# A change to a kernel

A Trainium2 kernel in raw Bass. Each change is traced through the code before it is run; then its result is given, and at the end why.

## The inputs

From the reference program:

~~~python
kernel_name = 'mk_conv_preact_d4_conv_nchw128_4a3cc7'
~~~

The reference program's inputs, by name, type and shape:

~~~text
x: float32 [8, 128, 64, 64]
L0_conv_conv_w: float32 [64, 64, 3, 3]
L0_conv_conv_b: float32 [64]
L0_conv_expand_w: float32 [64, 128]
L0_conv_concat_w: float32 [128, 64]
L0_conv_concat_b: float32 [64]
L0_conv_ln_g: float32 [64]
L0_conv_ln_b: float32 [64]
L0_conv_in_w: float32 [64, 256]
L0_conv_in_b: float32 [256]
L0_conv_conv1d_w: float32 [3, 128]
L0_conv_conv1d_b: float32 [128]
L0_conv_xproj_w: float32 [128, 36]
L0_conv_dt_w: float32 [4, 128]
L0_conv_dt_b: float32 [128]
L0_conv_A_log: float32 [128, 16]
L0_conv_D_ssm: float32 [128]
L0_conv_out_w: float32 [128, 64]
L0_conv_out_b: float32 [64]
L1_conv_w_down: float32 [128, 128, 9]
L1_conv_w_up: float32 [128, 128, 9]
L1_conv_w_right: float32 [128, 128, 9]
L1_conv_w_left: float32 [128, 128, 9]
L2_conv_w1: float32 [128, 128, 5, 1]
L2_conv_w3: float32 [128, 1, 3, 1]
L2_conv_w4: float32 [128, 3, 1, 8]
L3_conv_offset_w: float32 [27, 128, 3, 3]
L3_conv_offset_b: float32 [27]
L3_conv_dcn_w: float32 [128, 128, 3, 3]
L3_conv_dcn_b: float32 [128]
L3_conv_gamma: float32 [128]
L3_conv_beta: float32 [128]
~~~

## The kernel

This version passes the check below. Parts that the changes do not touch are left out, as marked.

~~~python
from contextlib import ExitStack
import concourse.bass as bass
import numpy as np
from concourse import mybir
F32 = mybir.dt.float32
F32R = mybir.dt.float32r
U32 = mybir.dt.uint32
ALU = mybir.AluOpType
ACT = mybir.ActivationFunctionType
AX_X = mybir.AxisListType.X
P = 128
B, H, W = 8, 64, 64
HW = H * W
CH = 512
NCH = HW // CH
ROWS = CH // W
HALF = 64
NS = 16
PADH, PADW = 3, 2
HP, WP = H + 2 * PADH, W + 2 * PADW
# ... lines 21 to 24 left out
def after(eng, sem, k, lag=0):
    eng.wait_ge(sem, k + (1 + CREDIT - lag))
def apart(eng, passed):
    eng.sem_inc(passed, 1)
def host_constants():
# ... lines 30 to 38 left out
    small = np.concatenate([ident, group_mean, mean64, centre, pick], axis=1)
# ... lines 40 to 45 left out
    return small, base.reshape(P, -1)
def group_norm_scales(nc, ctx_outer, G):
    with ExitStack() as ctx:
        tag = G.tag
        mv = ctx.enter_context(nc.sbuf_tensor(f"gn_mv{tag}", [P, B, 2], F32))
        moments = ctx.enter_context(nc.sbuf_tensor(f"gn_moments{tag}", [P, 2, B], F32))
        mean = ctx.enter_context(nc.sbuf_tensor(f"gn_mean{tag}", [P, 2, B], F32))
        var = ctx.enter_context(nc.sbuf_tensor(f"gn_var{tag}", [P, B], F32))
        ps = ctx.enter_context(nc.psum_tensor(f"gn_ps{tag}", [P, 2, B], F32))
# ... lines 55 to 57 left out
        with nc.Block() as block:
            @block.vector
            def _(dve):
                for b in range(B):
                    nc.vector.bn_aggr(mv[:, b, :], G.stats[:, b, :, :].rearrange("p c s -> p (c s)")).then_inc(s_step, 1)
                dve.wait_ge(s_step, S + B)
                nc.vector.tensor_copy(moments[:, 0, :], mv[:, :, 0]).then_inc(s_step, 1)
                nc.vector.tensor_tensor(var[:], mv[:, :, 0], mv[:, :, 0], ALU.mult).then_inc(s_step, 1)
                dve.wait_ge(s_step, S + B + 2)
                nc.vector.tensor_tensor(moments[:, 1, :], mv[:, :, 1], var[:], ALU.add).then_inc(s_step, 1)
                dve.wait_ge(s_ps, done + 1)
                nc.vector.tensor_copy(mean[:], ps[:]).then_inc(s_step, 1)
                dve.wait_ge(s_step, S + B + 4)
                nc.vector.tensor_tensor(var[:], mean[:, 0, :], mean[:, 0, :], ALU.mult).then_inc(s_step, 1)
                dve.wait_ge(s_step, S + B + 5)
                nc.vector.tensor_tensor(mean[:, 1, :], mean[:, 1, :], var[:], ALU.subtract).then_inc(s_step, 1)
                dve.wait_ge(s_std, done + 1)
                nc.vector.reciprocal(G.rstd[:], mv[:, :, 0]).then_inc(s_step, 1)
                dve.wait_ge(s_step, S + B + 7)
                nc.vector.scalar_tensor_tensor(G.shift[:], mean[:, 0, :], -1.0, G.rstd[:], ALU.mult, ALU.mult).then_inc(s_step, 1)
                dve.wait_ge(s_step, S + B + 8)
            @block.tensor
            def _(pe):
                pe.wait_ge(s_step, S + B + 3)
                nc.tensor.matmul(ps[:].rearrange("p a b -> p (a b)"), G.group_mean, moments[:].rearrange("p a b -> p (a b)"),
                                 start=True, stop=True).then_inc(s_ps, 1)
            @block.scalar
# ... lines 85 to 109 stand in the diff
    ON_POOL = (1, 2, 4, 5, 7)
    with ExitStack() as ctx:
        def sb(name, shape, dt=F32):
            return ctx.enter_context(nc.sbuf_tensor(name, shape, dt))
        def sem(name):
            return ctx.enter_context(nc.semaphore(name))
# ... lines 116 to 122 left out
        zero = sb("prop_zero", [P, NI, PAD])
        x1 = sb("prop_x1", [P, NB, HW])
        ps = [ctx.enter_context(nc.psum_tensor(f"prop_ps{s}", [P, 2, NI, W], F32)) for s in range(NG)]
        sums = [sb("prop_sum", [P, NI, W])] * NG
        s_zero, s_edge = sem("p_zero"), sem("p_edges_zero")
# ... lines 128 to 137 left out
        XV = G.X[:].rearrange("p b (h w) -> p b h w", h=H)
# ... lines 139 to 147 left out
        with nc.Block() as block:
            @block.sync
            def _(sp):
                sp.dma_start(raw[:], G.d[names[0]]).then_inc(s_raw, 16)
                for b in range(NB):
                    sp.dma_start(x1[:, b, :], x1_dram[:, b * HW:(b + 1) * HW]).then_inc(s_x1[b], 16)
                weights2.load(sp)
                for d in range(1, 4):
                    sp.wait_ge(s_wlo, d)
                    sp.dma_start(raw[:], G.d[names[d]]).then_inc(s_raw, 16)
                for b in range(NB, B):
                    who, n = adder(b - NB)
                    sp.wait_ge(s_add[who], n)
                    sp.dma_start(x1[:, b % NB, :], x1_dram[:, b * HW:(b + 1) * HW]).then_inc(s_x1[b % NB], 16)
            @block.gpsimd
            def _(pool):
                pool.memset(zero[:].rearrange("p a b -> p (a b)"), 0.0).then_inc(s_zero, 1)
                for d in range(4):
                    pool.wait_ge(s_whi, d + 1)
                    pool.tensor_tensor(w_lo[:, d % 2, :], raw[:], w_hi[:, d % 2, :].bitcast(F32), ALU.subtract).then_inc(s_wlo, 1)
                weights2.make(pool)
                for b in ON_POOL:
                    pool.wait_ge(s_new[b // NI], 4 * LINES)
                    pool.wait_ge(s_hi[b // NI], 4 * H)
                    pool.wait_ge(s_lo[b // NI], 4 * H)
                    pool.wait_ge(s_x1[b % NB], 16 * (b // NB + 1))
                    pool.tensor_tensor(G.X[:, b, :], G.X[:, b, :], x1[:, b % NB, :], ALU.add).then_inc(s_add[1], 1)
            @block.scalar
            def _(act):
                act.wait_ge(s_zero, 1)
                for line_part in hi + lo:
                    for side in (0, PAD + W):
                        act.activation(line_part[:, :, side:side + PAD], zero[:], ACT.Copy).then_inc(s_edge, 1)
# ... lines 181 to 189 left out
                for d in range(4):
                    for s in range(NG):
                        if d == 0:
                            for b in (NI * s, NI * s + 1):
                                act.activation(G.X[:, b, :], G.X[:, b, :], ACT.Identity, bias=G.shift[:, b:b + 1],
                                               scale=G.rstd[:, b:b + 1]).then_inc(s_norm[s], 1)
# ... lines 196 to 206 left out
            @block.tensor
            def _(pe):
                pe.wait_ge(s_edge, 8)
                for d in range(4):
                    pe.wait_ge(s_wlo, d + 1)
                    with pe.Fori(1, H) as t:
                        for s in range(NG):
                            pe.wait_ge(s_hi[s], t + H * d)
                            for k in range(TAPS):
                                pe.matmul(ps[s][:, 1, :, :], w_lo[:, d % 2, k * P:(k + 1) * P], hi[s][:, :, k:k + W],
                                          start=(k == 0), stop=False, skip_group_check=True)
                            pe.wait_ge(s_lo[s], t + H * d)
                            for k in range(TAPS):
                                mm = pe.matmul(ps[s][:], w_hi[:, d % 2, k * P:(k + 1) * P], parts[s][:, :, :, k:k + W],
                                               start=False, stop=(k == TAPS - 1), skip_group_check=True)
                            mm.then_inc(s_conv[s], 1)
            @block.vector
            def _(dve):
# ... lines 225 to 228 left out
                for d in range(4):
                    for s in range(NG):
                        if d == 0:
                            for b in (NI * s + 2, NI * s + 3):
                                dve.tensor_scalar(G.X[:, b, :], G.X[:, b, :], G.rstd[:, b:b + 1], G.shift[:, b:b + 1],
# ... lines 234 to 247 left out
                for b in range(B):
                    who, n = adder(b)
                    if not who:
                        dve.wait_ge(s_x1[b % NB], 16 * (b // NB + 1))
                        dve.tensor_tensor(G.X[:, b, :], G.X[:, b, :], x1[:, b % NB, :], ALU.add).then_inc(s_add[0], 1)
                    dve.wait_ge(s_add[who], n)
                    for c in range(NCH):
                        dve.bn_stats(G.stats[:, b, c, :], G.X[:, b, c * CH:(c + 1) * CH]).then_inc(s_stat, 1)
                dve.wait_ge(s_stat, B * NCH)
class Layer2Weights:
    def __init__(self, nc, G, outer, ctx):
        def sb(where, name, shape):
            return where.enter_context(nc.sbuf_tensor(name, shape, F32))
        self.G = G
        G.w7, G.edge, G.w4 = sb(outer, "l2_w7", [P, K7, P]), sb(outer, "l2_edge", [P, 4, P]), sb(outer, "l2_w4", [P, GT, P])
        self.w1, self.w3 = sb(ctx, "l2_w1", [P, K1, P]), sb(ctx, "l2_w3", [P, K3, P])
        self.w4g, self.tmp = sb(ctx, "l2_w4g", [P, GT, 8]), sb(ctx, "l2_tmp", [P, P])
        self.landed = ctx.enter_context(nc.semaphore("c_weights_landed"))
        self.made = ctx.enter_context(nc.semaphore("c_weights_made"))
    def load(self, sp):
        d = self.G.d
        sp.dma_start(self.w1[:], d["l2_w1"]).then_inc(self.landed, 16)
        sp.dma_start(self.w3[:].rearrange("p a o -> p (a o)"), d["l2_w3"].to_broadcast([P, K3 * P])).then_inc(self.landed, 16)
        sp.dma_start(self.w4g[:], d["l2_w4"]).then_inc(self.landed, 16)
    def make(self, pool):
        w7, edge, w4, w1, w3, tmp = self.G.w7, self.G.edge, self.G.w4, self.w1, self.w3, self.tmp
        pool.wait_ge(self.landed, 48)
        n = 0
        def done(ins):
            nonlocal n
            n += 1
            ins.then_inc(self.made, 1)
            pool.wait_ge(self.made, n)
# ... lines 281 to 288 left out
                    first = False
        for e, (a, b1) in enumerate([(0, 3), (0, 4), (2, 0), (2, 1)]):
            done(pool.tensor_tensor(tmp[:], w1[:, b1, :], w3[:, a, :], ALU.mult))
            done(pool.tensor_scalar(edge[:, e, :], tmp[:], -1.0, None, ALU.mult))
# ... lines 293 to 299 stand in the diff
        expand = sb("w_expand", [P, HALF])
        concat = sb("w_concat", [P, HALF])
        folded = sb("w_folded", [P, P])
        in_raw = sb("w_in_raw", [P, 2 * P])
        cols = sb("w_cols", [P, 16])
        xproj = sb("w_xproj", [P, 36])
        inw = sb("w_inw", [P, P])
        c1row = sb("w_c1row", [P, 3 * P])
# ... lines 308 to 314 stand in the diff
            @block.gpsimd
            def _(pool):
                for t in (T.pairs, T.low, T.direct, folded, in_raw, cols, T.bc, T.out, T.fin_b, T.dt_b):
                    flat = t[:] if len(t.shape) == 2 else t[:].rearrange("p a b -> p (a b)")
                    pool.memset(flat, 0.0).then_inc(s_zero, 1)
# ... lines 320 to 327 stand in the diff
                         (out_b[0:HALF, :], "out_b"), (d_ssm, "D_ssm"), (c1w, "conv1d_w"), (T.conv1d_b[:], "conv1d_b"),
                         (xproj[:], "xproj_w"), (xdt[:], "xproj_dtT"), (dtw[:], "dt_w"), (T.dt_b[:], "dt_b"),
                         (T.A[:], "A_log"), (T.out[:, 0:HALF], "out_w"), (T.in_b[:], "in_b"),
                         (T.fin_b[HALF:P, :], "conv_b"), (T.fin_b[0:HALF, :], "concat_b")]
                for dst, name in loads:
                    sp.dma_start(dst, G.d[name]).then_inc(s_ld, 16)
                sp.dma_start(T.pairs[HALF:P, :, HALF:P], G.d["conv_w"][:, 0:3, :]).then_inc(s_ld, 16)
                sp.dma_start(T.pairs[0:HALF, :, HALF:P], G.d["conv_w"][:, 3:6, :]).then_inc(s_ld, 16)
                for k in range(2):
# ... lines 337 to 346 stand in the diff
                pe.wait_ge(s_ld, 1000)
                pe.matmul(ps[0:HALF, 0, 0:HALF], concat[:], expand[:], start=True, stop=True).then_inc(s_mm, 1)
                pe.matmul(ps[0:HALF, 4, 0:HALF], expand[:], concat[:], start=True, stop=True).then_inc(s_mm, 1)
                pe.wait_ge(s_v, 2)
                pe.matmul(ps[:, 0, :], folded[:], G.centre, start=True, stop=True).then_inc(s_mm, 1)
                pe.matmul(ps[:, 4, 0:1], G.centre, concat_b, start=True, stop=True).then_inc(s_mm, 1)
                pe.wait_ge(s_v, 4)
                pe.matmul(ps[:, 0, :], xdt[:], dtw[:], start=True, stop=True).then_inc(s_mm, 1)
                for h in range(2):
                    pe.matmul(ps[:, 4, h:h + 1], in_raw[:, h * P:(h + 1) * P], ln_b, start=True, stop=True).then_inc(s_mm, 1)
# ... lines 357 to 365 stand in the diff
                dve.tensor_copy(T.direct[0:HALF, 0:HALF], ps[0:HALF, 4, 0:HALF]).then_inc(s_v, 1)
                dve.wait_ge(s_mm, 4)
                dve.tensor_copy(T.centred[:], ps[:, 0, :]).then_inc(s_v, 1)
                dve.tensor_copy(T.centred_b[:], ps[:, 4, 0:1]).then_inc(s_v, 1)
                dve.wait_ge(s_mm, 7)
                dve.tensor_copy(T.dt[:], ps[:, 0, :]).then_inc(s_v, 1)
                dve.tensor_tensor(T.in_b[:], T.in_b[:], ps[:, 4, 0:2], ALU.add).then_inc(s_v, 1)
                dve.tensor_scalar(inw[:], in_raw[:, 0:P], ln_g, None, ALU.mult).then_inc(s_v, 1)
                dve.tensor_scalar(T.inz[:], in_raw[:, P:2 * P], ln_g, None, ALU.mult).then_inc(s_v, 1)
                dve.wait_ge(s_v, 7)
                dve.scalar_tensor_tensor(T.scan_b[:, 0:1], c1w[:, 2:3], T.in_b[:, 0:1], T.conv1d_b[:], ALU.mult, ALU.add).then_inc(s_v, 1)
                dve.wait_ge(s_v, 9)
                dve.scalar_tensor_tensor(T.scan_b[:, 1:2], c1w[:, 1:2], T.in_b[:, 0:1], T.scan_b[:, 0:1], ALU.mult, ALU.add).then_inc(s_v, 1)
                dve.wait_ge(s_v, 10)
                dve.scalar_tensor_tensor(T.scan_b[:, 2:3], c1w[:, 0:1], T.in_b[:, 0:1], T.scan_b[:, 1:2], ALU.mult, ALU.add).then_inc(s_v, 1)
                for k in range(3):
                    dve.tensor_tensor(T.scan_in[:, k, :], inw[:], c1row[:, k * P:(k + 1) * P], ALU.mult).then_inc(s_v, 1)
                dve.tensor_scalar(T.D[:], d_ssm, 1.0, None, ALU.mult).then_inc(s_v, 1)
                for k in range(2):
                    dve.tensor_copy(T.bc[:, 32 * k:32 * k + NS], xproj[:, 4:4 + NS]).then_inc(s_v, 1)
# ... lines 386 to 394 stand in the diff
    NB = 4
    LEAD = 3
    KEEP = 2
    with ExitStack() as ctx:
        def sb(name, shape, dt=F32):
            return ctx.enter_context(nc.sbuf_tensor(name, shape, dt))
        class T:
            pass
        T.pairs, T.low = sb("m_pairs", [P, 3, P]), sb("m_low", [P, 2, P])
        T.direct, T.centred, T.dt, T.bc, T.out = (sb(f"m_{n}", [P, P]) for n in ("direct", "centred", "dt", "bc", "out"))
        T.inz = sb("m_inz", [P, P])
        T.scan_in = sb("m_scan_in", [P, 3, P])
        T.pick = sb("m_pick", [P, 32], F32R)
        T.A = sb("m_A", [P, NS])
        T.in_b = sb("m_in_b", [P, 2])
        T.scan_b = sb("m_scan_b", [P, 3])
        T.scale_hw, T.shift_hw = sb("m_scale_hw", [P, B]), sb("m_shift_hw", [P, B])
# ... lines 412 to 418 stand in the diff
        xnc = sb("m_xnc", [P, 4, CH])
        tc = sb("m_tc", [P, CH])
        sq = sb("m_sq", [P, CH])
        un = sb("m_un", [P, 2, 2 + CH])
# ... lines 423 to 426 left out
        res = sb("m_res", [P, 2, CH])
        xc = sb("m_xc", [P, 2, CH])
        dt = sb("m_dtv", [P, 2, CH])
        dtx = sb("m_dtx", [P, 2, CH])
# ... lines 431 to 436 stand in the diff
        dA, hc, h, Cb = slots(2, NDA), slots(3, NHC), slots(4, NS), slots(6, NS)
        pf = [ctx.enter_context(nc.psum_tensor(f"m_pf{i}", [P, CH], F32)) for i in range(2)]
        pB = ctx.enter_context(nc.psum_tensor("m_pB", [P, NB, CH], F32))
        pY = ctx.enter_context(nc.psum_tensor("m_pY", [P, CH], F32))
        pO = ctx.enter_context(nc.psum_tensor("m_pO", [P, CH], F32))
# ... lines 442 to 445 left out
        def sem(name):
            q = ctx.enter_context(nc.semaphore("m_" + name))
            credited.append(q)
            return q
        s.p1, s.sq, s.var, s.lnv, s.rstd, s.u = (sem(n) for n in ("p1", "sq", "var", "lnv", "rstd", "u"))
        s.halo, s.z, s.sz, s.cv, s.xc = (sem(n) for n in ("halo", "z", "sz", "cv", "xc"))
        s.dtp, s.bc, s.xb, s.abs, s.e, s.ln, s.blo = (sem(n) for n in ("dtp", "bc", "xb", "abs", "e", "ln", "blo"))
        s.one, s.r1, s.r2, s.r3, s.dt, s.dtx = (sem(n) for n in ("one_plus", "rest1", "rest2", "rest3", "dt", "dtx"))
        s.dterm, s.y, s.out, s.fin, s.add = (sem(n) for n in ("dterm", "y", "out", "fin", "add"))
        s.st = ctx.enter_context(nc.semaphore("m_stats"))
        s.B, s.dA, s.U, s.S, s.HC, s.sum = (sem(n) for n in ("B", "dA", "U", "S", "HC", "sum"))
        s.norm, s.xn, s.c_out = sem("norm"), sem("xn"), sem("c_out")
        s.border = sem("border")
        s.c_stored = sem("c_stored")
        s.C = [ctx.enter_context(nc.semaphore(f"m_C_landed{q}")) for q in range(4)]
        s.xa = [ctx.enter_context(nc.semaphore(f"m_xa_landed{i}")) for i in range(2)]
        s.xbl = [ctx.enter_context(nc.semaphore(f"m_xb_landed{i}")) for i in range(2)]
        s.res = [ctx.enter_context(nc.semaphore(f"m_res_landed{i}")) for i in range(2)]
        s.stored = ctx.enter_context(nc.semaphore("m_stored"))
        s.passed = ctx.enter_context(nc.semaphore("m_waits_passed"))
# ... lines 466 to 475 left out
        def front_pe(g, b, c, what):
            pe, par = nc.tensor, c % 2
            if what == "centre":
                after(pe, s.norm, g)
                after(pe, s.c_out, g, 1)
                pe.matmul(pf[0][:], T.centred[:], xnc[:, c % 4, :], start=True, stop=True).then_inc(s.p1, 1)
            if what == "variance":
                after(pe, s.sq, g)
                after(pe, s.xb, g, 1)
# ... lines 485 to 505 left out
        def front_act(g, b, c, what):
            act, par = nc.scalar, c % 2
            if what == "norm":
# ... lines 509 to 511 left out
                def tokens(part, first, last):
                    return act.activation(xnc[part, c % 4, first:last], xa[part, par, first:last], ACT.Identity,
                                          bias=G.shift[part, bass.ds(b, 1)], scale=G.rstd[part, bass.ds(b, 1)])
                if c == NCH - 1:
                    act.activation(xnc[HALF:P, c % 4, CH - W:CH], T.zero[HALF:P, 0:W], ACT.Copy)
# ... lines 517 to 520 left out
            if what == "halo":
                after(act, s.u, g, 1)
                after(act, s.cv, g, 2)
                act.activation(un[:, par, 0:2], T.zero[:, 0:2] if c == 0 else un[:, 1 - par, CH:CH + 2],
                               ACT.Copy).then_inc(s.halo, 1)
            if what == "pad":
# ... lines 527 to 529 left out
                def rows(part, first, last):
                    return act.activation(xn[part, par, first:last, 1:1 + W], xb[part, par, first:last, :], ACT.Identity,
                                          bias=T.shift_hw[part, bass.ds(b, 1)], scale=T.scale_hw[part, bass.ds(b, 1)])
                if c == 0:
                    act.activation(xn[HALF:P, par, 0, :], T.zero[HALF:P, :], ACT.Copy)
                    rows(slice(0, HALF), 0, ROWS)
                    rows(slice(HALF, P), 1, ROWS + 2).then_inc(s.xn, 1)
                elif c == NCH - 1:
                    act.activation(xn[HALF:P, par, ROWS + 1, :], T.zero[HALF:P, :], ACT.Copy)
                    rows(slice(0, P), 0, ROWS + 1).then_inc(s.xn, 1)
                else:
                    rows(slice(0, P), 0, ROWS + 2).then_inc(s.xn, 1)
# ... lines 542 to 546 left out
            if what == "deviation":
                after(act, s.var, g)
                act.activation(sq[:], pf[1][:], ACT.Ln, bias=G.eps5[:, 0:1]).then_inc(s.lnv, 1)
                after(act, s.lnv, g)
                act.activation(sq[:], sq[:], ACT.Exp, scale=-0.5).then_inc(s.rstd, 1)
# ... lines 552 to 564 left out
            if what == "dt argument":
# ... lines 566 to 569 left out
                act.activation(dt[:, par, :], pf[1][:], ACT.Relu, bias=T.dt_b[:, 0:1]).then_inc(s.xb, 1)
                after(act, s.abs, g)
                act.activation(ea[:], ea[:], ACT.Exp, scale=-1.0).then_inc(s.e, 1)
# ... lines 573 to 586 left out
        def front_pool(g, b, c, what):
            pool, par = nc.gpsimd, c % 2
            if what == "normalise":
                after(pool, s.rstd, g)
# ... lines 591 to 606 left out
            if what == "dt":
                after(pool, s.r3, g)
                after(pool, s.xb, g)
# ... lines 610 to 615 left out
        def program(eng, at, chunk, front, finish, before=lambda: None):
# ... lines 617 to 621 left out
            def image(b, last):
# ... lines 623 to 626 left out
                for c in range(NCH):
                    prev = place(c - 1) if c else (b * NCH - 1, b - 1, NCH - 1) if last else None
# ... lines 629 to 638 left out
        with nc.Block() as block:
            @block.sync
            def _(sp):
                def x_centre(g, b, c):
                    after(sp, s.norm, g, 2)
                    apart(sp, s.passed)
                    sp.dma_start(xa[0:HALF, c % 2, :], x_dram[bass.ds(b, 1), 0:HALF, c * CH:(c + 1) * CH]
                                 .rearrange("o p f -> p (o f)")).then_inc(s.xa[c % 2], 16)
                    n = CH - W * (c == NCH - 1)
                    sp.dma_start(xa[HALF:P, c % 2, 0:n], x_dram[bass.ds(b, 1), HALF:P, c * CH + W:c * CH + W + n]
                                 .rearrange("o p f -> p (o f)")).then_inc(s.xa[c % 2], 16)
                def x_hw(g, b, c):
                    after(sp, s.xn, g, 2)
                    top, bottom = int(c == 0), int(c == NCH - 1)
                    first, last = c * ROWS - 1 + top, (c + 1) * ROWS + 1 - bottom
                    apart(sp, s.passed)
                    sp.dma_start(xb[HALF:P, c % 2, top:ROWS + 2 - bottom, :].rearrange("p h w -> p (h w)"),
                                 x_dram[bass.ds(b, 1), HALF:P, first * W:last * W]
                                 .rearrange("o p f -> p (o f)")).then_inc(s.xbl[c % 2], 16)
                    sp.dma_start(xb[0:HALF, c % 2, 0:ROWS, :].rearrange("p h w -> p (h w)"),
                                 x_dram[bass.ds(b, 1), HALF:P, c * CH:(c + 1) * CH]
                                 .rearrange("o p f -> p (o f)")).then_inc(s.xbl[c % 2], 16)
                def residual(g, b, c):
                    sp.dma_start(res[:, c % 2, :], x_dram[bass.ds(b, 1), :, c * CH:(c + 1) * CH]
# ... lines 663 to 677 left out
                def reload(b):
                    apart(sp, s.passed)
                    sp.dma_start(G.X[:, bass.ds(b, 1), :].rearrange("p o f -> p (o f)"),
                                 x1_dram[:, bass.ds(b * HW, HW)]).then_inc(G.x_landed[b], 16)
                def image(b, first=False, reloading=False, last=False):
# ... lines 683 to 686 left out
                    for c in range(NCH):
# ... lines 688 to 696 left out
                        if reloading and c == 0:
                            sp.wait_ge(s.stored, 16 * g)
                            reload(b - 1)
                        if not (last and c == NCH - 1):
# ... lines 701 to 707 stand in the diff
                    x_hw(c, 0, c)
                spread_C(0, 0)
                image(0, first=True)
# ... lines 711 to 714 left out
                image(B - 1, last=True)
# ... lines 716 to 723 left out
                for b in range(B):
                    sp.wait_ge(G.x_landed[b], 32)
# ... lines 726 to 728 left out
            @block.tensor
            def _(pe):
# ... lines 731 to 745 left out
                def taps(g, c):
                    out = pO[:].rearrange("p (h w) -> p h w", w=W)
                    after(pe, s.fin, g, 1)
                    yield pe.matmul(pO[:], T.direct[:], xnc[:, c % 4, :], start=True, stop=False)
                    after(pe, s.xn, g)
                    for k in range(3):
                        yield pe.matmul(out, T.pairs[:, k, :], xn[:, c % 2, 0:ROWS, k:k + W], start=False, stop=False)
                    for k in range(2):
                        yield pe.matmul(out, T.low[:, k, :], xn[:, c % 2, 2:2 + ROWS, 2 * k:2 * k + W], start=False, stop=False)
                def chunk(g, b, c, prev, parts_ahead):
                    tap = taps(g, c)
                    for n in range(NS):
# ... lines 758 to 767 left out
                        for _ in range(CONV_AT.get(n, 0)):
# ... lines 769 to 771 left out
                    for k in LATE_SUM_AT.values():
                        sum_state(g, k)
                    project_out(g, c)
                pe.matmul(pY[:], G.ident, G.small[:, 0:CH], start=True, stop=True).then_inc(s.border, 1)
# ... lines 776 to 782 stand in the diff
                def result(g, b, c):
                    after(act, s.out, g)
                    after(act, s.add, g, 1)
                    act.activation(fin[:], pO[:], ACT.Relu, bias=T.fin_b[:, 0:1]).then_inc(s.fin, 1)
                def decay(g, n, par):
                    m = NS * g + n
                    if n == 0:
                        after(act, s.dt, g)
                    after(act, s.S, m, NDA)
                    act.activation(dA[:, n % NDA, :], dt[:, par, :], ACT.Exp, scale=T.A[:, n:n + 1]).then_inc(s.dA, 1)
                def chunk(g, b, c, prev, parts_ahead):
                    for n in range(NS):
                        if n < NS - LEAD:
                            decay(g, n + LEAD, c % 2)
                        else:
                            decay(g + 1, n + LEAD - NS, 1 - c % 2)
                        if n == 3:
                            direct_term(g, c)
                        if prev and n == 4:
                            result(*prev)
                        parts_ahead(n)
# ... lines 804 to 812 stand in the diff
                    if n % 4 == 0:
                        pool.wait_ge(s.C[n // 4], 16 * g + 16)
                    after(pool, s.sum, m, NHC)
                    pool.tensor_tensor(hc[:, n % NHC, :], h[:, n, :], Cb[:, n, :], ALU.mult).then_inc(s.HC, 1)
                def result(g, b, c):
                    pool.wait_ge(s.res[c % 2], 8 * g + (16 - 8 * (c % 2)))
                    after(pool, s.fin, g)
                    pool.tensor_tensor(res[:, c % 2, :], res[:, c % 2, :], fin[:], ALU.add).then_inc(s.add, 1)
                def chunk(g, b, c, prev, parts_ahead):
                    for n in range(NS):
                        weigh(g, n)
                        if prev and n == 6:
                            result(*prev)
                        parts_ahead(n)
                program(pool, POOL_AT, chunk, front_pool, result)
            @block.vector
            def _(dve):
# ... lines 830 to 833 left out
                def chunk(g, b, c, prev, parts_ahead):
# ... lines 835 to 841 left out
                    for n in range(NS):
# ... lines 843 to 849 left out
                        dve.tensor_tensor_scan(h[:, n, :], dA[:, n % NDA, :], pB[:, n % NB, :],
                                               T.zero[:, 0:1] if c == 0 else h[:, n, CH - 1:CH],
# ... lines 852 to 854 left out
                def finish(g, b, c):
                    gated(g, c)
                    for i in range(B):
                        dve.wait_ge(G.x_landed[i], 32)
                        for k in range(NCH):
                            dve.bn_stats(G.stats[:, i, k, :], G.X[:, i, k * CH:(k + 1) * CH]).then_inc(s.st, 1)
                program(dve, {}, chunk, None, finish)
                dve.wait_ge(s.st, B * NCH)
def layers2_and_3(nc, G, x3_dram, out):
# ... lines 864 to 896 left out
    with ExitStack() as ctx:
        def sb(name, shape, dt=F32):
            return ctx.enter_context(nc.sbuf_tensor(name, shape, dt))
        def sem(name):
            return ctx.enter_context(nc.semaphore(name))
        table = nc.dram_tensor("corner_table", (2, E, E, 4 * P), F32).ap()
# ... lines 903 to 908 left out
        s_const, s_zero, s_border = sem("d_constants"), sem("d_zeros"), sem("d_border_zeroed")
        with ExitStack() as ctx2:
            def sb2(name, shape, dt=F32):
                return ctx2.enter_context(nc.sbuf_tensor(name, shape, dt))
            def bank(name, shape):
                return ctx2.enter_context(nc.psum_tensor(name, shape, F32))
            xn2 = sb2("l2_xn", [P, 2, ROWS + 2 * PADH, WP])
            gate = sb2("l2_gate", [P, CH])
            zero = sb2("d_zero", [P, PADH * WP])
# ... lines 918 to 922 left out
            xn = sb2("d_xn", [P, 2, ROWS + 2, W + 2])
# ... lines 924 to 964 left out
            s_wnow, s_inow, s_r0, s_st = sem("d_w_now"), sem("d_idx_now"), sem("d_corner0"), sem("d_stats")
# ... lines 966 to 969 left out
            XV = G.X[:].rearrange("p b (h w) -> p b h w", h=H)
            XF = G.X[:].rearrange("p b f -> p (b f)")
            SF = G.stats[:].rearrange("p b c s -> p (b c) s")
            SI = G.stats[:].rearrange("p b c s -> p b (c s)")
# ... lines 974 to 993 left out
            with nc.Block() as block:
                @block.sync
                def _(sp):
# ... lines 997 to 1002 left out
                    sp.wait_ge(s_zero, 5)
# ... lines 1004 to 1012 left out
                    def image(s):
# ... lines 1014 to 1018 left out
                        sp.dma_start(x3_dram[q] if isinstance(q, int) else
                                     x3_dram[bass.ds(q, 1)].rearrange("o p f -> p (o f)"),
                                     G.X[:, q, :]).then_inc(s_x3, 16)
# ... lines 1022 to 1037 left out
                def _(pool):
                    pool.memset(xn2[:].rearrange("p a h w -> p (a h w)"), 0.0).then_inc(s_zero, 1)
                    pool.memset(zero[:], 0.0).then_inc(s_zero, 1)
                    pool.memset(ring[:].rearrange("p r e -> p (r e)"), 0.0).then_inc(s_zero, 1)
                    pool.memset(xn[:].rearrange("p a h w -> p (a h w)"), 0.0).then_inc(s_zero, 1)
                    pool.memset(tb[:], 0.0).then_inc(s_zero, 1)
                    pool.wait_ge(s_zero, 5)
                    flat = table.rearrange("a y x e -> (a y x) e")
# ... lines 1046 to 1068 left out
                def _(act):
                    act.wait_ge(s_zero, 5)
# ... lines 1071 to 1111 left out
                    def prepare(s, n):
                        if s.preparing:
# ... lines 1114 to 1123 left out
                            if n == NORM_AT + 2:
                                after(act, s_gn, GN * q + 8)
                                act.activation(t3[:, 1:2], t3[:, 0:1], ACT.Sqrt, bias=G.eps5[:, 0:1]).then_inc(s_sd, 1)
# ... lines 1127 to 1169 left out
                def _(pe):
# ... lines 1171 to 1268 left out
                def _(dve):
                    def update(q, i):
# ... lines 1271 to 1282 left out
                        dve.bn_stats(SF[:, gL, :], x).then_inc(s_st2, 1)
# ... lines 1284 to 1313 left out
                    def indices(q, i, first, last):
                        gT = NCH * q + i
                        def do(step, make, alone=False):
                            if not first <= step < last:
# ... lines 1318 to 1353 left out
                    def statistics(gG):
                        dve.wait_ge(s_out, gG + (1 + CREDIT))
                        apart(dve, s_passed_dve)
                        dve.bn_stats(SF[:, gG, :], XF[:, bass.ds(CH * gG, CH)]).then_inc(s_st, 1)
                    def sample(s, c, k):
# ... lines 1359 to 1376 left out
                        if k == 3 and not (s.first and c == 0):
                            statistics(gG - 1)
                        if k == 5 and (s.preparing or c + 1 < NCH):
                            next_chunk(*((s.p, c + 1) if c + 1 < NCH else (s.q, 0)))
                    def prepare(s, n):
# ... lines 1382 to 1389 left out
                        if s.ahead(T_INDEX, n):
                            q, (i, steps) = s.ahead(T_INDEX, n)
                            if not s.sampling and (i, steps) == (0, STEPS[0]):
                                dve.wait_ge(s_const, 16 * 7)
                                dve.wait_ge(s_zero, 5)
# ... lines 1395 to 1400 left out
                    passes(dve, image, lambda: next_chunk(0, 0), lambda: statistics(B * NCH - 1))
                    dve.wait_ge(s_st, B * NCH)
# ... lines 1403 to 1405 left out
        scale, shift = sb("b_scale", [P, 1]), sb("b_shift", [P, 1])
# ... lines 1407 to 1411 left out
        with nc.Block() as block:
            @block.vector
            def _(dve):
                dve.bn_aggr(mv[:], G.stats[:].rearrange("p b c s -> p (b c s)")).then_inc(s_step, 1)
                dve.wait_ge(s_std, 1)
                dve.reciprocal(scale[:], std[:]).then_inc(s_step, 1)
                dve.wait_ge(s_step, 2)
                dve.tensor_tensor(scale[:], scale[:], vecs[:, 1:2], ALU.mult).then_inc(s_step, 1)
                dve.wait_ge(s_step, 3)
                dve.tensor_tensor(mv[:, 1:2], mv[:, 0:1], scale[:], ALU.mult).then_inc(s_step, 1)
                dve.wait_ge(s_step, 4)
                dve.tensor_tensor(shift[:], vecs[:, 2:3], mv[:, 1:2], ALU.subtract).then_inc(s_step, 1)
                for n in range(2 * B):
                    b, h = n // 2, n % 2
                    dve.wait_ge(s_z, n + 1)
                    x = G.X[:, b, h * HB:(h + 1) * HB]
                    dve.scalar_tensor_tensor(x, z[:, n % 2, :], 0.1, z[:, n % 2, :], ALU.mult, ALU.max).then_inc(s_y, 1)
                    dve.wait_ge(s_y, n + 1)
                    dve.wait_ge(s_x3[n % 4], 16 * (n // 4 + 1))
                    dve.tensor_tensor(x, x, x3[:, n % 4, :], ALU.add).then_inc(s_sum, 1)
            @block.scalar
            def _(act):
                act.wait_ge(s_step, 1)
                act.activation(std[:], mv[:, 1:2], ACT.Sqrt, bias=G.eps5[:, 0:1]).then_inc(s_std, 1)
                act.wait_ge(s_step, 5)
                for n in range(2 * B):
                    b, h = n // 2, n % 2
                    if n >= 2:
                        act.wait_ge(s_y, n - 1)
                    act.activation(z[:, n % 2, :], G.X[:, b, h * HB:(h + 1) * HB], ACT.Identity,
                                   bias=shift[:, 0:1], scale=scale[:, 0:1]).then_inc(s_z, 1)
            @block.gpsimd
            def _(pool):
                for n in range(2 * B):
                    b, h = n // 2, n % 2
                    if n >= 4:
                        pool.wait_ge(s_sum, n - 3)
                    pool.dma_start(x3[:, n % 4, :], x3_dram[b][:, h * HB:(h + 1) * HB]).then_inc(s_x3[n % 4], 16)
            @block.sync
            def _(sp):
                for n in range(2 * B):
                    b, h = n // 2, n % 2
                    sp.wait_ge(s_sum, n + 1)
                    sp.dma_start(out[b][:, h * HB:(h + 1) * HB], G.X[:, b, h * HB:(h + 1) * HB]).then_inc(s_stored, 16)
                sp.wait_ge(s_stored, 16 * 2 * B)
def build_program(nc, d, out):
    class G:
        pass
    G.d = d
# ... lines 1461 to 1463 left out
    with ExitStack() as ctx:
        def sb(name, shape, dt=F32):
            return ctx.enter_context(nc.sbuf_tensor(name, shape, dt))
        G.X = sb("X", [P, B, HW])
        G.stats = sb("stats", [P, B, NCH, 6])
        G.small = sb("small", [P, 4 * P + 32])
        G.ident = G.small[:, 0:P]
        G.group_mean = G.small[:, P:2 * P]
        G.mean64 = G.small[:, 2 * P:3 * P]
        G.centre = G.small[:, 3 * P:4 * P]
        G.pick = G.small[:, 4 * P:4 * P + 32]
        G.eps5 = sb("eps5", [P, 1])
        G.rstd = sb("rstd", [P, B])
        G.shift = sb("shift", [P, B])
# ... lines 1478 to 1488 stand in the diff
        return np.ascontiguousarray(a)
    small, base = host_constants()
    o = {"x": c(i["x"].reshape(B, P, HW)), "small": small, "base": base}
# ... lines 1492 to 1533 left out
~~~

## The check

Each version is built for the chip and then run in the instruction-level simulator with its race detector on. The run must end, and the outputs must be finite and agree with the reference within bounds. A version can fail by a data race, a semaphore race, a deadlock, NaN or inf, wrong values, a read of memory that it has not written, or a refusal by the build. The simulator fills memory that was never written with NaN and refuses most reads of bytes that still belong to an earlier tile.

## Change 1, to the kernel above

~~~diff
--- before.py
+++ after.py
@@ -85,25 +85,6 @@
             def _(act):
                 act.wait_ge(s_step, S + B + 6)
                 nc.scalar.activation(mv[:, :, 0], mean[:, 1, :], ACT.Sqrt, bias=G.eps5[:, 0:1]).then_inc(s_std, 1)
-def load_image_and_statistics(nc, G, x_dram):
-    with ExitStack() as ctx:
-        s_c = ctx.enter_context(nc.semaphore("constants_landed"))
-        s_st = ctx.enter_context(nc.semaphore("load_stats_done"))
-        with nc.Block() as block:
-            @block.sync
-            def _(sp):
-                sp.dma_start(G.small[:], G.d["small"]).then_inc(s_c, 16)
-                for b in range(B):
-                    sp.dma_start(G.X[:, b, :], x_dram[b]).then_inc(G.x_landed[b], 16)
-                sp.wait_ge(s_c, 16)
-            @block.vector
-            def _(dve):
-                nc.vector.memset(G.eps5[:], 1e-5).then_inc(s_st, 1)
-                for b in range(B):
-                    dve.wait_ge(G.x_landed[b], 16)
-                    for c in range(NCH):
-                        nc.vector.bn_stats(G.stats[:, b, c, :], G.X[:, b, c * CH:(c + 1) * CH]).then_inc(s_st, 1)
-                dve.wait_ge(s_st, 1 + B * NCH)
 def layer1(nc, G, outer, x1_dram):
     NG, NI, PAD, LINES = 2, 4, TAPS // 2, H - 1
     NB = 3
@@ -293,7 +274,7 @@
         for k in range(GT):
             done(pool.tensor_copy(w4[:, k, :].rearrange("p (r g) -> p r g", g=8),
                                   self.w4g[:, k:k + 1, :].to_broadcast([P, P // 8, 8])))
-def layer0_weights(nc, G, T):
+def load_images_and_weights(nc, G, T, x_dram, clear):
     with ExitStack() as ctx:
         def sb(name, shape, dt=F32):
             return ctx.enter_context(nc.sbuf_tensor(name, shape, dt))
@@ -308,7 +289,9 @@
         xdt = sb("w_xdt", [4, P])
         dtw = sb("w_dtw", [4, P])
         ps = ctx.enter_context(nc.psum_tensor("w_ps", [P, 8, P], F32))
-        s_zero, s_ld, s_mm, s_v = [ctx.enter_context(nc.semaphore(f"w0_{n}")) for n in ("zero", "landed", "products", "made")]
+        s_zero, s_ld, s_mm, s_v, s_hw, s_st = [ctx.enter_context(nc.semaphore(f"w0_{n}"))
+                                               for n in ("zero", "landed", "products", "made", "halves_landed", "stats")]
+        s_exp = ctx.enter_context(nc.semaphore("w0_exponential"))
         concat_b, ln_g, ln_b, out_b, d_ssm = (cols[:, k:k + 1] for k in range(5))
         c1w = cols[:, 5:8]
         with nc.Block() as block:
@@ -320,8 +303,14 @@
                 pool.memset(T.one[:], 1.0).then_inc(s_zero, 1)
                 pool.memset(T.minus[:], -1.0).then_inc(s_zero, 1)
                 pool.memset(T.zero[:], 0.0).then_inc(s_zero, 1)
+                for flat in clear:
+                    pool.memset(flat, 0.0).then_inc(s_zero, 1)
+                pool.wait_ge(s_zero, 13 + len(clear))
             @block.sync
             def _(sp):
+                sp.dma_start(G.small[:], G.d["small"]).then_inc(s_ld, 16)
+                for b in range(4):
+                    sp.dma_start(G.X[:, b, :], x_dram[b]).then_inc(G.x_landed[b], 16)
                 sp.wait_ge(s_zero, 13)
                 loads = [(expand[:], "expand_wT"), (concat[:], "concat_w"), (in_raw[0:HALF, :], "in_w"),
                          (concat_b[0:HALF, :], "concat_b"), (ln_g[0:HALF, :], "ln_g"), (ln_b[0:HALF, :], "ln_b"),
@@ -337,10 +326,9 @@
                     sp.dma_start(T.low[HALF:P, k, HALF:P], G.d["conv_w"][:, 6 + 2 * k, :]).then_inc(s_ld, 16)
                 sp.dma_start(T.direct[HALF:P, HALF:P], G.d["conv_w"][:, 7, :]).then_inc(s_ld, 16)
                 sp.dma_start(c1row[:], G.d["conv1d_row"].to_broadcast([P, 3 * P])).then_inc(s_ld, 16)
-                for half in (0, HALF):
-                    sp.dma_start(T.scale_hw[half:half + HALF, :], G.rstd[HALF:P, :]).then_inc(s_ld, 16)
-                    sp.dma_start(T.shift_hw[half:half + HALF, :], G.shift[HALF:P, :]).then_inc(s_ld, 16)
-                sp.wait_ge(s_ld, 16 * (len(loads) + 10))
+                for b in range(4, B):
+                    sp.dma_start(G.X[:, b, :], x_dram[b]).then_inc(G.x_landed[b], 16)
+                sp.wait_ge(s_ld, 16 * (len(loads) + 7))
                 sp.sem_inc(s_ld, 1000)
             @block.tensor
             def _(pe):
@@ -357,9 +345,16 @@
             @block.scalar
             def _(act):
                 act.wait_ge(s_ld, 1000)
-                act.activation(T.A[:], T.A[:], ACT.Exp).then_inc(s_zero, 1)
+                act.activation(T.A[:], T.A[:], ACT.Exp).then_inc(s_exp, 1)
             @block.vector
             def _(dve):
+                def statistics(first, last):
+                    for b in range(first, last):
+                        dve.wait_ge(G.x_landed[b], 16)
+                        for c in range(NCH):
+                            nc.vector.bn_stats(G.stats[:, b, c, :], G.X[:, b, c * CH:(c + 1) * CH]).then_inc(s_st, 1)
+                nc.vector.memset(G.eps5[:], 1e-5).then_inc(s_st, 1)
+                statistics(0, 4)
                 dve.wait_ge(s_ld, 1000)
                 dve.wait_ge(s_mm, 2)
                 dve.tensor_copy(folded[0:HALF, 0:HALF], ps[0:HALF, 0, 0:HALF]).then_inc(s_v, 1)
@@ -386,9 +381,19 @@
                 dve.tensor_copy(T.bc[:, HALF:HALF + NS], xproj[:, 4 + NS:4 + 2 * NS]).then_inc(s_v, 1)
                 dve.tensor_copy(T.pick[:], G.pick).then_inc(s_v, 1)
                 dve.tensor_tensor(T.fin_b[0:HALF, :], T.fin_b[0:HALF, :], out_b[0:HALF, :], ALU.add).then_inc(s_v, 1)
-                dve.wait_ge(s_zero, 14)
+                dve.wait_ge(s_exp, 1)
                 dve.tensor_scalar(T.A[:], T.A[:], -1.0, None, ALU.mult).then_inc(s_v, 1)
                 dve.wait_ge(s_v, 21)
+                statistics(4, B)
+                dve.wait_ge(s_st, 1 + B * NCH)
+        group_norm_scales(nc, ctx, G)
+        with nc.Block() as block:
+            @block.sync
+            def _(sp):
+                for half in (0, HALF):
+                    sp.dma_start(T.scale_hw[half:half + HALF, :], G.rstd[HALF:P, :]).then_inc(s_hw, 16)
+                    sp.dma_start(T.shift_hw[half:half + HALF, :], G.shift[HALF:P, :]).then_inc(s_hw, 16)
+                sp.wait_ge(s_hw, 64)
 def layer0(nc, G, x_dram, x1_dram, c_dram):
     NDA = 8
     NHC = 8
@@ -412,7 +417,6 @@
         T.centred_b, T.conv1d_b, T.dt_b, T.fin_b, T.one, T.minus, T.D = (
             sb(f"m_{n}", [P, 1]) for n in ("cb", "c1b", "dtb", "finb", "one", "minus", "D"))
         T.zero = sb("m_zero", [P, W + 2])
-        layer0_weights(nc, G, T)
         xa = sb("m_xa", [P, 2, CH])
         xb = sb("m_xb", [P, 2, ROWS + 2, W])
         xn = sb("m_xn", [P, 2, ROWS + 2, W + 2])
@@ -431,6 +435,8 @@
         sz = sb("m_sz", [P, 4, CH])
         bcf = sb("m_bcf", [P, 2, CH])
         bcs = sb("m_bcs", [P, 2, CH], F32R)
+        load_images_and_weights(nc, G, T, x_dram, (xn[:].rearrange("p a h w -> p (a h w)"), xb[:].rearrange("p a h w -> p (a h w)"),
+                                                   xnc[:].rearrange("p a f -> p (a f)")))
         XF = G.X[:].rearrange("p b f -> p (b f)")
         def slots(first, n):
             return XF[:, first * HW:first * HW + n * CH].rearrange("p (n t) -> p n t", t=CH)
@@ -701,7 +707,6 @@
                             spread_C(g + 1, (c + 1) % NCH)
                 for q in credited:
                     sp.sem_inc(q, CREDIT)
-                after(sp, s.border, 3)
                 for c in range(3):
                     x_centre(c, 0, c)
                 for c in range(2):
@@ -776,7 +781,7 @@
                 program(pe, PE_AT, chunk, front_pe, finish, lambda: [spread_B(0, n, 0) for n in range(3)])
             @block.scalar
             def _(act):
-                after(act, s.border, 3)
+                after(act, s.border, 0)
                 def direct_term(g, c):
                     after(act, s.y, g, 1)
                     act.activation(pY[:], xc[:, c % 2, :], ACT.Copy, scale=T.D[:, 0:1]).then_inc(s.dterm, 1)
@@ -804,9 +809,6 @@
                 program(act, ACT_AT, chunk, front_act, result, lambda: [decay(0, n, 0) for n in range(LEAD)])
             @block.gpsimd
             def _(pool):
-                pool.memset(xn[:].rearrange("p a h w -> p (a h w)"), 0.0).then_inc(s.border, 1)
-                pool.memset(xb[:].rearrange("p a h w -> p (a h w)"), 0.0).then_inc(s.border, 1)
-                pool.memset(xnc[:].rearrange("p a f -> p (a f)"), 0.0).then_inc(s.border, 1)
                 def weigh(g, n):
                     m = NS * g + n
                     after(pool, s.S, m)
@@ -1478,11 +1480,11 @@
         G.gn_sems = [ctx.enter_context(nc.semaphore(n)) for n in ("gn_step", "gn_group_moments", "gn_std")]
         G.gn_done = 0
         G.x_landed = [ctx.enter_context(nc.semaphore(f"x_landed{b}")) for b in range(B)]
-        load_image_and_statistics(nc, G, d["x"])
         for n, stage in (("L0", lambda: layer0(nc, G, d["x"], x1, c_rows)), ("L1", lambda: layer1(nc, G, ctx, x1)),
                          ("L2", lambda: layers2_and_3(nc, G, x3, out))):
             G.tag = n
-            group_norm_scales(nc, ctx, G)
+            if n != "L0":
+                group_norm_scales(nc, ctx, G)
             stage()
 def lay_out(i):
     def c(a):
~~~

### Trace

1. The hunks, in order.
 - `load_image_and_statistics` goes, with `constants_landed`, `load_stats_done` and its block.
 - `layer0_weights` becomes `load_images_and_weights`, taking `x_dram` and `clear`.
 - Semaphores `s_hw`, `s_st` and `s_exp` appear; Exp moves from `s_zero` to `s_exp`.
 - Pool clears the `clear` tiles and waits for `s_zero` at `13 + len(clear)`.
 - Sync loads `G.small` on `s_ld`, images 0 to 3 before the weights and 4 to 7 after; the total becomes `len(loads) + 7`.
 - DVE takes over `eps5` and `bn_stats`, in two halves.
 - `group_norm_scales` runs inside the function, then a block copies `T.scale_hw` and `T.shift_hw` on `s_hw`.
 - In `layer0` the call moves from before `xa` to after `bcs`.
 - The sync border wait goes, the scalar one drops to 0, and three Pool memsets leave the main block.
 - `build_program` skips the outer group norm for L0.

2. `s_zero`. The Pool list holds ten tiles, then `T.one`, `T.minus` and `T.zero`, which makes 13. The three cleared tiles are `xn`, `xb` and `xnc`, so the last wait is for 16. Sync still waits for 13, and all its DMA destinations are among the first 13 or need no clearing. Can another engine now meet that 13? Exp increments `s_exp`, so only Pool raises `s_zero`. The Trainium skill's PSUM page calls the GpSimd queue strict FIFO; the increments come from one queue, and the old code used the same 13 there. No second source remains.

3. `s_ld`. Counting `loads`: expand, concat and in_w are 3; concat_b, ln_g and ln_b are 3; out_b, D_ssm, conv1d_w and conv1d_b are 4; xproj, xdt, dtw and dt_b are 4; A_log, out_w and in_b are 3; conv_b and concat_b are 2. That is 19. The others are two pairs, two low, one direct, one c1row and `small`, which is 7. The wait is 16*26 = 416, below 1000, and then 1000 is added. PE, ACT and DVE wait for 1000, so they cannot pass early, and `G.centre` and `G.pick` have landed by then. This count closes.

4. Images and statistics. `G.X[:, b, :]` increments `G.x_landed[b]` by 16; `statistics` waits for 16 before each image. The first half runs b = 0 to 3, the middle trip b = 4 follows `dve.wait_ge(s_v, 21)`, and the last is b = 7. `s_st` ends at 1 + 64 = 65, which is waited for. Later waits for 32 come after `reload` adds the second 16. Could sync wait on DVE in a cycle? Sync waits only for Pool's 13 and its own landings, so no cycle forms.

5. Exp and `T.A`. ACT waits for `s_ld` at 1000, then increments `s_exp`; DVE waits `s_exp` at 1 before negating. The DVE increment is still number 21 of `s_v`. `T.fin_b` and the rest are unchanged.

6. Group norm. `G.tag = n` is set before `stage()`, so the names exist. It reads `G.stats` after the load block ends, with DVE's 65 reached. Its last wait is `S + B + 8`, so `G.rstd` and `G.shift` are done when the next block copies them. Four copies of 16 make 64, matching `s_hw`. `G.eps5` is written by the first DVE memset.

7. PSUM. `w_ps` is 8*128*4 = 4096 bytes, two banks, and `gn_ps` takes one. `pf`, `pB`, `pY` and `pO`, which need 2 + 4 + 1 + 1 = 8 banks, are allocated after the call returns. PSUM is enough.

8. Border. The three memsets leave the main block, so `s.border` gets the credit plus one increment from the PE matmul. `after(act, s.border, 0)` waits for `1 + CREDIT`, which that one increment meets. The sync wait protected `xa` and `xb` loads from the clearing; the clearing now finishes in an earlier block, with Pool waiting for 16. Nothing hangs here.

9. SBUF with the call moved. Previously the `w_` tiles were freed before `xa` was allocated; now they are live above every main-loop tile. The Trainium skill's SBUF page gives about 208 KiB usable, 212992 bytes. Outer tiles: `X` 131072, `stats` 1536, `small` 2176, `eps5`, `rstd` and `shift` 68, together 134852.

10. The `T` tiles: pairs 1536, low 1024, five squares 2560, inz 512, scan_in 1536, pick 128, A 64, in_b 8, scan_b 12, scale and shift 64, seven columns 28, zero 264. The sum is 7736, giving 142588.

11. Main tiles: xa 4096, xb 5120, xn 5280, xnc 8192, tc 2048, sq 2048, un 4112, res, xc, dt and dtx 16384, sz 8192, bcf 4096, bcs 4096. The sum is 63664, giving 206252 before the omitted lines.

12. The load tiles: expand 256, concat 256, folded 512, in_raw 1024, cols 64, xproj 144, inw 512, c1row 1536, xdt 512, dtw 512. The sum is 5328, giving 211580. The group norm adds 64 + 64 + 64 + 32 = 224 while they are live: 211804. Against the page's figure, that leaves about 1,200 bytes.

13. Do other main tiles exist? `act.activation(fin[:], pO[:], ...)` needs 512 fp32 columns, 2048 bytes, and `ea[:]` is used as an Exp buffer in the chain with `dt` and `pf[1]`, probably the same size. Neither definition is printed. Four lines, between `un` and `res`, are left out, exactly where such tiles are allocated. One 2048-byte tile there passes the page's figure by about 860 bytes, two by about 2,900. Against the page's figure, the visible tiles of the old main loop left about 6,700 bytes. Whether `fin` or `ea` is instead a view of an existing buffer is not shown.

14. Weighing. Counts, waits and lifetimes all close. The remaining exposure is space: the visible sum already stands within about 1,200 bytes of the page's figure, and `fin` and `ea` must have storage. The refusal would come at build time, ahead of any run. The forecast is a build refusal for lack of SBUF, uncertain only because the allocations of `fin` and `ea` are left out.

Verdict before the run: the build refuses it (chance of passing: 36 in 100).

### Result

The version passed the check. It also gave the right result on a Trainium2 chip.

## Why change 1 passed

A near version failed with a semaphore race:

~~~text
SemaphoreRace: DVE (I-191) waits for semaphore $111 w0_zero >= 14, which can be met by Pool (I-65) (incremented it to 14) and also by Activation (I-123) (incremented it to 17): on hardware the wait may pass after either.
~~~

From that version to this one:

~~~diff
--- before.py
+++ after.py
@@ -292,4 +292,5 @@
         s_zero, s_ld, s_mm, s_v, s_hw, s_st = [ctx.enter_context(nc.semaphore(f"w0_{n}"))
                                                for n in ("zero", "landed", "products", "made", "halves_landed", "stats")]
+        s_exp = ctx.enter_context(nc.semaphore("w0_exponential"))
         concat_b, ln_g, ln_b, out_b, d_ssm = (cols[:, k:k + 1] for k in range(5))
         c1w = cols[:, 5:8]
@@ -305,5 +306,5 @@
                 for flat in clear:
                     pool.memset(flat, 0.0).then_inc(s_zero, 1)
-                pool.wait_ge(s_zero, 14 + len(clear))
+                pool.wait_ge(s_zero, 13 + len(clear))
             @block.sync
             def _(sp):
@@ -345,5 +346,5 @@
             def _(act):
                 act.wait_ge(s_ld, 1000)
-                act.activation(T.A[:], T.A[:], ACT.Exp).then_inc(s_zero, 1)
+                act.activation(T.A[:], T.A[:], ACT.Exp).then_inc(s_exp, 1)
             @block.vector
             def _(dve):
@@ -381,5 +382,5 @@
                 dve.tensor_copy(T.pick[:], G.pick).then_inc(s_v, 1)
                 dve.tensor_tensor(T.fin_b[0:HALF, :], T.fin_b[0:HALF, :], out_b[0:HALF, :], ALU.add).then_inc(s_v, 1)
-                dve.wait_ge(s_zero, 14)
+                dve.wait_ge(s_exp, 1)
                 dve.tensor_scalar(T.A[:], T.A[:], -1.0, None, ALU.mult).then_inc(s_v, 1)
                 dve.wait_ge(s_v, 21)
~~~

The place where this could most easily have broken is `s_zero`. Pool's old 13 memsets (ten tiles, then `T.one`, `T.minus`, `T.zero`) are followed by three more for `clear`, so Pool alone reaches 16. In the old kernel Pool stopped at 13, so `dve.wait_ge(s_zero, 14)` could be met only by the Exp.

The near version kept Exp on `s_zero`. Its message fits those counts: Pool (I-65) brings the count to 14 with its first added memset, Activation (I-123) brings it to 17, and the wait of DVE (I-191) for 14 can be met by either. The value then no longer shows that `T.A` holds the exponential when DVE negates it.

Here Exp does `.then_inc(s_exp, 1)` and DVE does `dve.wait_ge(s_exp, 1)`, with a single producer. `s_zero` is raised by Pool alone, and its last wait, `13 + len(clear)`, equals 16, without the Exp that `14 + len(clear)` counted. The rule, that unordered increments of two engines must not each be able to meet one wait, comes from the message.

Space held as well: the build accepted the version. The result given is a pass in the simulator and a right result on the chip.

The trace in hindsight. The refusal forecast in step 14 went wrong. Step 13 leaned to `fin[:]` and `ea[:]` having SBUF of their own, `ea[:]` "probably the same size", though it noted that a view was possible; step 14 turned that into "must have storage" and a refusal. The printed kernel also has views: `dA, hc, h, Cb = slots(2, NDA), slots(3, NHC), slots(4, NS), slots(6, NS)` are working buffers cut from `G.X` through `XF`, which take no new space; whether `fin` and `ea` are such is not shown. A name that is used need not be an allocation.

The printed total, recounted, is 211804 bytes against the page's about 208 KiB, so what was shown fitted that figure with about 1,200 to spare. The page's figure is also only approximate ("≈208 KiB"). A partial sum within the limit does not by itself show a refusal.

Step 8 has one false detail: the cleared tiles are `xn`, `xb` and `xnc`, so the old sync wait guarded the `xb` loads from the clearing, and `xa` was never cleared.

Steps 2 and 5 reached the deciding lines correctly: Pool as the only source of `s_zero`, and `s_exp` for the Exp. Step 5 did not set `s_exp` against the old wait for 14, which the three added memsets would have made ambiguous. That was the reason for the new semaphore.

To carry over. When increments are added to a semaphore that a second engine also raises, list every increment that can reach each waited value, and check that each one the wait does not count is ordered after the wait or after the increments that it counts.
